# A change to a kernel

A Trainium2 kernel in raw Bass. Each change is traced through the code before it is run; then its result is given, and at the end why.

## The inputs

From the reference program:

~~~python
kernel_name = 'mk_gnn_resnorm_d4_gnn_r8_4827f5'
~~~

The reference program's inputs, by name, type and shape:

~~~text
x: float32 [1250, 768]
src: int32 [20000]
dst: int32 [20000]
edge_type_34: int32 [20000]
edge_weight1: float32 [20000, 1]
L0_gnn_W_ah: float32 [768, 768]
L0_gnn_b_ah: float32 [768]
L0_gnn_W0: float32 [768, 768]
L0_gnn_a_src0: float32 [4, 192]
L0_gnn_a_dst0: float32 [4, 192]
L0_gnn_b0: float32 [768]
L0_gnn_W1: float32 [768, 768]
L0_gnn_a_src1: float32 [4, 192]
L0_gnn_a_dst1: float32 [4, 192]
L0_gnn_b1: float32 [768]
L0_gnn_W2: float32 [768, 768]
L0_gnn_a_src2: float32 [4, 192]
L0_gnn_a_dst2: float32 [4, 192]
L0_gnn_b2: float32 [768]
L0_gnn_W_out: float32 [2304, 768]
L0_gnn_b_out: float32 [768]
L1_gnn_W: float32 [768, 768]
L1_gnn_b: float32 [768]
L2_gnn_W: float32 [64, 64]
L2_gnn_attn_l: float32 [1, 12, 64]
L2_gnn_attn_r: float32 [1, 12, 64]
L2_gnn_W_res: float32 [64, 64]
L3_gnn_W_rel: float32 [34, 768, 768]
L3_gnn_W_root: float32 [768, 768]
L3_gnn_b_rgcn: float32 [768]
L3_gnn_W_gcn: float32 [768, 768]
L3_gnn_b_gcn: float32 [768]
~~~

## The kernel

This version passes the check below. Parts that the changes do not touch are left out, as marked.

~~~python
from contextlib import ExitStack, contextmanager
import concourse.bass as bass
from concourse import mybir
F32 = mybir.dt.float32
F32R = mybir.dt.float32r
BF16 = mybir.dt.bfloat16
I32 = mybir.dt.int32
U16 = mybir.dt.uint16
ALU = mybir.AluOpType
ACT = mybir.ActivationFunctionType
AX = mybir.AxisListType.X
P = 128
N = 1250
NT = (N + P - 1) // P
NP = NT * P
D = 768
KC = D // P
HALF = D // 2
E = 20000
EP, ET = 125, 160
R = 34
RT = (E + R * (P - 1)) // P + 1
GT = 4
BG = (E + NT * (GT * P - 1)) // (GT * P)
BT = BG * GT
CW = NP + R
REC = 4
NONE = -1.0e30
SLOPE = 0.2
EPS_LN = 1e-5
# ... lines 31 to 36 stand in the diff
    def __call__(self, ins):
        ins.then_inc(self.sem, 1)
        self.k += 1
        self.eng.wait_ge(self.sem, self.base + self.k)
    def count(self, ins):
        ins.then_inc(self.sem, 1)
        self.k += 1
    def wait(self):
        self.eng.wait_ge(self.sem, self.base + self.k)
    def carry(self):
        self.eng.sem_inc(self.carrier, 1)
    @contextmanager
    def loop(self, times, per):
        start = self.base + self.k
        with self.eng.Fori(0, times) as i:
            self.base, self.k = start + i * per, 0
            yield i
            assert self.k == per, (self.k, per)
        self.base, self.k = start + times * per, 0
def build(nc, a, out):
    ctx = ExitStack()
    with ctx:
        def sb(name, shape, dt=F32):
            return ctx.enter_context(nc.sbuf_tensor(name, shape, dt))
        def sem(name):
            return ctx.enter_context(nc.semaphore(name))
# ... lines 63 to 73 left out
        msg_d = dram("msg_d", (RT * P, D))
        relrec_d = dram("relrec_d", (P * RT, 2), I32)
# ... lines 76 to 83 left out
        relrec = sb("relrec", [P, (RT + 2) * 2], I32)
        drec = sb("drec", [P, BT * REC])
        tile_rel = sb("tile_rel", [1, RT], I32)
        group_dst = sb("group_dst", [1, BG], I32)
# ... lines 88 to 91 left out
        invs = sb("invs", [P, RT])
        with nc.sbuf_tensor("mask1", [P, NT * NP], BF16) as mask1, nc.sbuf_tensor("work", [P, WORK], F32) as work, \
             nc.sbuf_tensor("hbuf", [P, NT * (D + 12)], F32) as hbuf:
            pass
        with nc.sbuf_tensor("xsplit7", [P, 8 * D], F32R) as xsplit7:
# ... lines 97 to 99 left out
        wsplit = sb("wsplit", [P, 4 * KC * D], F32R)
        wplain = sb("wplain", [P, KC * D])
        hsplit = sb("hsplit", [P, NT * (D + 12)], F32R)
        ps = ctx.enter_context(nc.psum_tensor("ps", [P, 8, 512], F32))
        psf = ps[:, :, :].rearrange("p b n -> p (b n)")
# ... lines 105 to 109 left out
        class Carve:
            def __init__(self, region, size):
                self.region, self.size, self.at = region, size, 0
            def __call__(self, n, dt=F32, parts=P):
# ... lines 114 to 117 left out
                return v if dt is F32 else v.bitcast(dt)
        def tile_rows(j):
            return N - j * P if isinstance(j, int) and j == NT - 1 else P
# ... lines 121 to 133 left out
        class Dense:
            def __init__(self, name, rows, weights, w_at, rows_at, xt_at, bias=None, bias_at=None, beside=None, split=None, single=False, pieces=1):
# ... lines 136 to 148 left out
                K, nw = self.K, 16 * (self.K * pieces + (bias is not None))
# ... lines 150 to 155 left out
            def weight(self, c):
                return self.w_at[c // KC][:, c % KC, :] if isinstance(self.w_at, list) else self.w_at[:, c, :]
            def load(self, sp, parts=None):
                for r in range(self.K) if parts is None else parts:
                    sp.dma_start(self.w_at[r] if isinstance(self.w_at, list) else self.w_at[:, r * KC:(r + 1) * KC, :],
                                 self.w[r].rearrange("(c p) n -> p c n", p=P)).then_inc(self.w_in, 16)
                if self.bias is not None and (parts is None or 1 in parts):
# ... lines 163 to 165 left out
            def stream_tile(self, sp, j, u, rows=None):
# ... lines 167 to 170 left out
                if self.beside is not None:
                    sp.wait_ge(self.emptied, self.b["emptied"] + j + 1)
                    sp.dma_start(self.beside[1][0:n, u, :], self.beside[0][bass.ds(j * P, n), :]).then_inc(self.beside[2][u], 16)
            def stream(self, sp, first=0, last=NT // 2):
# ... lines 175 to 177 left out
                if last > 1:
                    with sp.Fori(0, NT // 2 - 2) as i:
# ... lines 180 to 183 left out
            def multiply(self, pe):
# ... lines 185 to 189 left out
                pe.wait_ge(self.w_in, self.b[self.pick] + 16 * (K * self.pieces + (self.bias is not None)))
                def turn(i, u, r):
# ... lines 192 to 196 left out
                    for c in range(KC):
                        last = pe.transpose(ps[:, 2 * (q % 2) + c // 3, (c % 3) * P:(c % 3 + 1) * P],
                                            self.rows_at[:, u, r, c * P:(c + 1) * P], ident[:, :])
                    last.then_inc(self.turned, 1)
                def times(i, u):
# ... lines 202 to 204 left out
                    if self.split is not None:
# ... lines 206 to 208 left out
                    for h in range(2):
                        o = ps[:, 4 + 2 * u + h, 0:HALF]
                        if self.split is not None:
                            for q, (x, w) in enumerate(((xhi, whi), (xhi, wlo), (xlo, whi))):
                                for c in range(KC):
                                    last = pe.matmul(o, x[:, u, c * P:(c + 1) * P], w[:, c * D + h * HALF:c * D + (h + 1) * HALF],
                                                     start=(q == 0 and c == 0), stop=(q == 2 and c == KC - 1))
                            continue
                        for c in range(K * KC):
                            last = pe.matmul(o, self.xt_at[:, u, c, :], self.weight(c)[:, h * HALF:(h + 1) * HALF],
                                             start=(c == 0), stop=(c == K * KC - 1 and self.bias is None))
                        if self.bias is not None:
                            last = pe.matmul(o, ones[0:1, :], self.bias_at[:, h * HALF:(h + 1) * HALF],
                                             start=False, stop=True)
                    last.then_inc(self.product, 1)
                if K == 1:
                    turn(0, 0, 0)
                    turn(0, 1, 0)
                    with pe.Fori(0, NT // 2 - 1) as i:
# ... lines 228 to 232 left out
                else:
                    with pe.Fori(0, NT // 2) as i:
# ... lines 235 to 238 left out
            def multiply_single(self, pe, between):
# ... lines 240 to 243 left out
                def turn(j):
                    pe.wait_ge(self.rows_in[j % 2], self.b["rows_in"] + 16 * (j // 2 + 1))
                    for c in range(KC):
                        last = pe.transpose(ps[:, c // 3, (c % 3) * P:(c % 3 + 1) * P], self.rows_at[:, j % 2, 0, c * P:(c + 1) * P],
                                            ident[:, :])
                    last.then_inc(self.turned, 1)
                def times(j):
                    pe.wait_ge(self.emptied, self.b["emptied"] + j + 2)
                    for h in range(2):
                        o = ps[:, 2 + h, 0:HALF]
                        for c in range(KC):
                            last = pe.matmul(o, self.xt_at[:, j % 2, c, :], self.weight(c)[:, h * HALF:(h + 1) * HALF],
                                             start=(c == 0), stop=(c == KC - 1 and self.bias is None))
                        if self.bias is not None:
                            last = pe.matmul(o, ones[0:1, :], self.bias_at[:, h * HALF:(h + 1) * HALF], start=False, stop=True)
                    last.then_inc(self.product, 1)
                turn(0)
                pe.wait_ge(self.w_in, self.b[self.pick] + 16 * (1 + (self.bias is not None)))
# ... lines 262 to 267 left out
            def take(self, act, i, u, col=None, step=None):
                K, j = self.K, 2 * i + u
                act.wait_ge(self.product, self.b["product"] + j + 1)
                for r in range(K):
                    q = K * u + r
                    act.wait_ge(self.turned, self.b["turned"] + 2 * K + 2 * K * i + q + 1)
                    if col is None:
                        ins = act.activation(self.xt_at[:, u, r * KC:(r + 1) * KC, :].rearrange("p (a b) n -> p a (b n)", a=2),
                                             ps[:, 0:2, 0:HALF] if self.single else ps[:, 2 * (q % 2):2 * (q % 2) + 2, 0:HALF], ACT.Copy)
                    else:
                        for c in range(KC):
                            ins = act.activation(self.xt_at[:, u, r * KC + c, :],
                                                 ps[:, 2 * (q % 2) + c // 3, (c % 3) * P:(c % 3 + 1) * P],
                                                 ACT.Relu, bias=col[:, r * KC + c:r * KC + c + 1])
                    if self.split is not None and col is None:
                        ins = act.activation(halves(self.split[2][:, u, :]), ps[:, 2 * (q % 2):2 * (q % 2) + 2, 0:HALF], ACT.Copy)
                    elif self.split is not None:
                        step(ins)
                        ins = act.activation(self.split[2][:, u, :], self.xt_at[:, u].rearrange("p c n -> p (c n)"), ACT.Copy)
                    ins.then_inc(self.taken, 1)
            def split_weights(self, v, step):
# ... lines 289 to 292 left out
                step(v.tensor_tensor(wlo, w, whi.bitcast(F32), ALU.subtract))
                v.sem_inc(s_w, 1)
            def low_rows(self, v, i, u):
# ... lines 296 to 298 left out
                v.tensor_tensor(xlo[:, u, :], self.xt_at[:, u].rearrange("p c n -> p (c n)"), xhi[:, u, :].bitcast(F32), ALU.subtract)\
                 .then_inc(s_x, 1)
            def take_and_empty(self, act, loop, per, empty, before=None):
                for u in range(2):
                    self.take(act, 0, u)
                with loop(NT // 2 - 1, per) as i:
                    if before is not None:
# ... lines 306 to 311 left out
            def psum(self, u):
                if self.single:
                    return ps[:, 2:4, 0:HALF]
                return ps[:, 4 + 2 * u:6 + 2 * u, 0:HALF]
        norm_var, norm_root = sem("norm_var"), sem("norm_root")
        class Norm:
# ... lines 318 to 322 left out
            def vector(self, v, step, z, j):
                st = small[:, 0:12].rearrange("p (a n) -> p a n", a=2)
                mv = small[:, 12:14]
                step.count(v.bn_stats(st[:, 0, :], z[:, 0:HALF]))
                step(v.bn_stats(st[:, 1, :], z[:, HALF:D]))
                step.carry()
                step(v.bn_aggr(mv, st))
                v.tensor_scalar(small[:, 14:15], mv[:, 1:2], EPS_LN, None, ALU.add).then_inc(self.var, 1)
                v.wait_ge(self.root, self.b + j + 1)
                step(v.reciprocal(small[:, 16:17], small[:, 15:16]))
                step(v.tensor_scalar(z, z, mv[:, 0:1], small[:, 16:17], ALU.subtract, ALU.mult))
# ... lines 334 to 349 left out
        padt, owners = c1(R, I32), c1(RT, parts=1)
# ... lines 351 to 356 left out
        padrel = ct[:, 0:4 * RT].bitcast(I32)
        paddst = hbuf[:, 0:BT * REC].rearrange("p (k c) -> p k c", c=REC)
# ... lines 359 to 372 left out
        PREFIX = [(0, 0, R, 7, RT, RT), (1, R, NT, 7 + (GT - 1).bit_length(), BT, BG)]
        def project(v, step, h, vecs, prod, lr_heads, j, HN):
            for vec, dest in zip(vecs, lr_heads):
                pr = prod.rearrange("p (h c) -> p h c", h=HN)
                step(v.tensor_tensor(pr, h, vec.rearrange("p (h c) -> p h c", h=HN), ALU.mult))
                step(v.tensor_reduce(dest[:, :, bass.ds(j, 1)].rearrange("p h j -> p (h j)"), pr, AX, ALU.add))
# ... lines 379 to 403 left out
        def act_phase1(act, step):
# ... lines 405 to 414 left out
            W_AH.take_and_empty(act, step.loop, 2, empty_x1)
# ... lines 416 to 419 left out
            for u in range(2):
                step(act.activation(hv[u][:, :, 192], ones[:, 0:4], ACT.Copy))
            for l in range(3):
                act.sem_inc(W_H[l].emptied, 2)
                def empty_h(j, u, i):
# ... lines 425 to 427 left out
                    for b in range(2):
                        step.count(act.activation(hv[u][:, 2 * b:2 * b + 2, 0:192],
                                                  W_H[l].psum(u)[:, b, :].rearrange("p (h c) -> p h c", h=2), ACT.Copy))
# ... lines 431 to 434 left out
                W_H[l].take_and_empty(act, step.loop, 4, empty_h)
        WITH_TILE = 2
        def pe_phase1(pe):
            pe.wait_ge(s_const, 2)
            def offsets(j):
                if j == 1:
                    pe.wait_ge(s_rowsum, 1)
                    pe.matmul(ps[:, 4, HALF:HALF + R + NT], tri[0:EP, :], small[0:EP, 0:R + NT], start=True, stop=True)
                    pe.matmul(ps[:, 5, HALF:HALF + R + NT], ones[0:EP, :], small[0:EP, 0:R + NT], start=True, stop=True).then_inc(s_offs, 1)
# ... lines 444 to 452 left out
            with pe.Fori(0, (BG - WITH_TILE * NT) // 2) as i:
                for u in range(2):
                    pe_group(pe, 2 * i + WITH_TILE * NT + u, u)
            for k in range(BG - (BG - WITH_TILE * NT) % 2, BG):
                pe_group(pe, k, k % 2)
        def dve_phase1(v, step):
# ... lines 459 to 469 left out
            step(v.scalar_tensor_tensor(relpay[:, :, 1], fbuf[:, 0, :], float(R), rec[:, :, 2], ALU.mult, ALU.add))
            for g, b0, nb, _, _, _ in PREFIX:
                key = rec[:, :, 2] if g == 0 else fbuf[:, 1, :]
                for b in range(nb):
                    step.count(v.tensor_scalar(marks[g][:, b * ET:(b + 1) * ET], key, float(b), None, ALU.is_equal))
                step.wait()
                step(v.tensor_tensor_scan(scans[g], marks[g], marks[g], 0.0, ALU.add, ALU.max))
# ... lines 477 to 479 left out
                step(v.tensor_tensor(tot[:, 1:nb], last[:, 1:nb], last[:, 0:nb - 1], ALU.subtract))
            v.sem_inc(s_rowsum, 1)
            v.wait_ge(s_offs, 1)
            step(v.tensor_copy(offs, ps[:, 4:6, HALF:HALF + R + NT]))
            v.sem_inc(s_offtaken, 1)
            for g, b0, nb, shift, nt, units in PREFIX:
# ... lines 486 to 488 left out
                step(v.tensor_scalar(ti, offs[:, 1, b0:b0 + nb], float((1 << shift) - 1), None, ALU.add))
                step(v.tensor_scalar(ti, ti, shift, None, ALU.arith_shift_right))
                step(v.tensor_copy(tf, ti))
                step(v.tensor_tensor_scan(ef, tf, tf, 0.0, ALU.add, ALU.max))
                step(v.tensor_tensor(tf, ef, tf, ALU.subtract))
                step(v.scalar_tensor_tensor(rowoff, tf[0:EP], float(1 << shift), offs[0:EP, 0, b0:b0 + nb], ALU.mult, ALU.add))
                step(v.tensor_scalar(rowoff, rowoff, -1.0, None, ALU.add))
                step(v.tensor_tensor(rowoff[:, 1:nb], rowoff[:, 1:nb], last[:, 0:nb - 1], ALU.subtract))
                for b in range(nb):
                    o = marks[g][:, b * ET:(b + 1) * ET]
                    step.count(v.scalar_tensor_tensor(o, scan3[:, b, :], rowoff[:, b:b + 1], o, ALU.add, ALU.mult))
                step.wait()
                pos = rec[:, :, 3] if g == 0 else fbuf[:, 0, :]
                step(v.tensor_reduce(pos, marks[g].rearrange("p (b t) -> p t b", b=nb), AX, ALU.add))
# ... lines 503 to 505 left out
                step(v.scalar_tensor_tensor(addr[:, g, :], ibuf[:, 1, :], float(nt), ibuf[:, 0, :], ALU.mult, ALU.add))
            v.sem_inc(s_addr, 1)
            for g, b0, nb, shift, nt, units in PREFIX:
                owner, endf = owners[:, 0:units], ends[g]
                step(v.memset(owner, 0.0))
                for b in range(nb):
                    step(v.scalar_tensor_tensor(owner, iota[0:1, 0:units], endf[0:1, b:b + 1], owner, ALU.is_ge, ALU.add))
                step(v.tensor_scalar((tile_rel if g == 0 else group_dst)[:, :], owner, float(nb - 1), None, ALU.min))
# ... lines 514 to 522 left out
            for l in range(2):
                with step.loop(NT // 2, 8) as i:
# ... lines 525 to 531 left out
                    dve_compare(v, k + 1, (k + 1) % 2)
                    dve_add(v, step, k)
                    if k == WITH_TILE * j:
                        projected(2, j, j % 2)
            k0 = WITH_TILE * NT
            pairs = (BG - 1 - k0) // 2
            with step.loop(pairs, 2) as i:
                for u in range(2):
                    dve_compare(v, 2 * i + k0 + u + 1, 1 - u)
                    dve_add(v, step, 2 * i + k0 + u)
            for k in range(k0 + 2 * pairs, BG):
                if k + 1 < BG:
                    dve_compare(v, k + 1, (k + 1) % 2)
                dve_add(v, step, k)
        def pool_phase1(g, step):
            step(g.memset(ones[:, :], 1.0))
            g.sem_inc(s_const, 1)
            step(g.memset(ident[:, :], 0.0))
            step(g.affine_select(out=ident[:, :], in_=ident[:, :], compare_op=ALU.not_equal, fill=1.0,
                                 base=0, pattern=[[-1, P]], channel_multiplier=1))
            step(g.affine_select(out=tri[:, :], in_=ones[:, :], compare_op=ALU.is_gt, fill=0.0,
                                 base=0, pattern=[[1, P]], channel_multiplier=-1))
            step(g.iota(iota[:, :], [[1, NP]], base=0, channel_multiplier=0))
            g.sem_inc(s_const, 1)
# ... lines 556 to 561 stand in the diff
            step(g.memset(ct[:, :], 0))
            g.sem_inc(s_tables, 1)
            g.wait_ge(s_addr, 1)
            scatter(g, 1)
            g.dma_start(drec[:, :], dstrec_d.rearrange("(p k) c -> p (k c)", p=P)).then_inc(s_recs, 16)
            scatter(g, 0)
            step(g.memset(relrec[:, 2 * RT:], 0))
            g.dma_start(relrec[:, 0:2 * RT], relrec_d.rearrange("(p k) c -> p (k c)", p=P)).then_inc(s_recs, 16)
            g.wait_ge(s_recs, 32)
        def scatter(g, which):
            before = 0 if which == 1 else 16 * (ET // WAYS)
            for t in range(ET):
                w = t % WAYS
                if before or t >= WAYS:
                    g.wait_ge(s_scat[w], before + 16 * (t // WAYS))
                g.indirect_dma_start(out=(relrec_d, dstrec_d)[which],
                                     out_offset=bass.IndirectOffsetOnAxis(addr[:, which, t:t + 1], 0),
                                     in_=(relpay[:, t, :], rec[:, t, :])[which], in_offset=None).then_inc(s_scat[w], 16)
            for w in range(WAYS):
                g.wait_ge(s_scat[w], before + 16 * (ET // WAYS))
        c2 = Carve(hbuf, NT * (D + 12))
        oh_t = c2(2 * GT * P, BF16).rearrange("p (u n) -> p u n", u=2 * GT)
        oh_s = c2(2 * GT * CW, BF16).rearrange("p (u n) -> p u n", u=2 * GT)
        s_oh = sem("onehots")
# ... lines 586 to 588 left out
        def group_loop(fori, group):
            with fori(BG // 2) as i:
                for u in range(2):
                    group(2 * i + u, u)
            if BG % 2:
                group(BG - 1, 0)
        def dve_compare(v, k, u):
            v.wait_ge(s_ctp, k + 1)
            slots = slice(GT * u, GT * (u + 1))
            dr = drec3[:, bass.ds(GT * k, GT), :]
            v.tensor_tensor(oh_t[:, slots, :], iota[:, 0:P].unsqueeze(1).to_broadcast([P, GT, P]),
                            dr[:, :, 1].unsqueeze(2).to_broadcast([P, GT, P]), ALU.is_equal)
            v.tensor_tensor(oh_s[:, slots, NP:CW], iota[:, 0:R].unsqueeze(1).to_broadcast([P, GT, R]),
                            dr[:, :, 2].unsqueeze(2).to_broadcast([P, GT, R]), ALU.is_equal)
            for w in range(GT):
                one = drec3[:, bass.ds(GT * k + w, 1), :].rearrange("p k c -> p (k c)")
                v.tensor_scalar(oh_s[:, GT * u + w, 0:NP], iota[:, :], one[:, 0:1], None, ALU.is_equal).then_inc(s_oh, 1)
        def dve_add(v, step, k):
            if isinstance(k, int) and k == 0:
# ... lines 608 to 611 left out
            step(v.tensor_tensor(c, counted, c, ALU.add))
            v.sem_inc(s_cta, 1)
        def pe_group(pe, k, u):
            pe.wait_ge(s_cta, k + 2)
            for w in range(GT):
                pe.wait_ge(s_oh, GT * k + w + 1)
                for n0 in range(0, CW, 512):
                    n1 = min(n0 + 512, CW)
                    last = pe.matmul(counted[:, n0:n1], oh_t[:, GT * u + w, :], oh_s[:, GT * u + w, n0:n1],
                                     start=(w == 0), stop=(w == GT - 1))
# ... lines 622 to 633 left out
        def dve_phase3(v, step):
# ... lines 635 to 638 left out
            with step.loop(NT // 2, 8) as i:
                for u in range(2):
# ... lines 641 to 644 left out
                    step(v.tensor_tensor(dg, dg, ident[:, :], ALU.add))
# ... lines 646 to 648 left out
                    step(v.tensor_reduce(deg[:, bass.ds(j, 1)], row, AX, ALU.add))
# ... lines 650 to 653 left out
        def pe_phase3(pe):
            pe.sem_inc(s_cturn, 2)
            with pe.Fori(0, NT // 2) as i:
# ... lines 657 to 663 left out
        def act_phase3(act):
            def row(j, u):
                act.wait_ge(s_cturn, j + 1)
                act.wait_ge(s_rused, j + 1)
                act.activation(crow[:, u, :], ct[:, bass.ds(j * CW, NP)], ACT.Copy).then_inc(s_row, 1)
            def turned(j, u):
                act.wait_ge(s_cturn, j + 3)
                act.activation(cnt3[:, :, bass.ds(j * P, P)], psf[:, u * 2048:u * 2048 + NP].rearrange("p (s n) -> p s n", n=P), ACT.Copy)\
                   .then_inc(s_cout, 1)
            act.sem_inc(s_cout, 2)
            act.wait_ge(s_cta, 2 + BG)
            row(0, 0)
            with act.Fori(0, NT // 2 - 1) as i:
# ... lines 677 to 686 left out
        class Attention:
# ... lines 688 to 716 left out
            def sp(self, sp, n, ahead=None):
                _, o_dram, load_from = self.layers[n]
                if load_from is not None:
                    sp.dma_start(hbuf[:, 0:NT * (D + self.HN)].rearrange("p (j n) -> p j n", j=NT),
                                 load_from.rearrange("(j p) n -> p j n", p=P)).then_inc(self.s_in_, 16)
                if ahead is not None:
# ... lines 723 to 725 left out
                with sp.Fori(0, self.HN) as h:
# ... lines 727 to 730 left out
            def pool(self, g, step, n):
# ... lines 732 to 736 left out
                with g.Fori(0, HN // 2) as i:
# ... lines 738 to 757 left out
                if self.narrow:
                    features(1, 1)
                    with g.Fori(0, HN // 2 - 1) as i:
# ... lines 761 to 765 left out
                else:
                    with g.Fori(0, HN) as i:
                        next_head(i + 1)
            def dve(self, v, step, n):
# ... lines 770 to 776 left out
                with step.loop(HN // 2, 2 * (NT + 1)) as i:
                    for u in range(2):
# ... lines 779 to 781 left out
                        for j in range(NT):
                            step(v.tensor_tensor_reduce(self.p[0][:, 0:N], self.mask[:, j, 0:N], psf[:, u * 1536:u * 1536 + N], 1.0, NONE,
                                                        ALU.add, ALU.max, self.mh[:, j:j + 1]))
# ... lines 785 to 791 left out
                step(v.tensor_tensor(M, M, y, ALU.add))
                step(v.tensor_tensor(y, M, Rr, ALU.add))
                step(v.scalar_tensor_tensor(M, y, SLOPE, y, ALU.mult, ALU.max))
                step.count(v.tensor_tensor(R1, Rr, M, ALU.subtract))
                step.count(v.scalar_tensor_tensor(R2, Rr, SLOPE, M, ALU.mult, ALU.subtract))
# ... lines 797 to 801 left out
                def T(i, g):
# ... lines 803 to 809 left out
                    v.scalar_tensor_tensor(self.t[g % 2], self.R1b[hh], l, self.t2[g % 2], ALU.add, ALU.max)\
# ... lines 811 to 816 left out
                def evict(i, hh):
# ... lines 818 to 822 left out
                    if not (isinstance(h, int) and H0 + h == 0):
                        v.wait_ge(self.s_stored, 16 * (H0 + h))
                    acc = ps[:, self.b0:self.b0 + self.banks, 0:self.tpb * (C + 1)].rearrange("p b (t c) -> p b t c", c=C + 1)
                    den = self.den.rearrange("p (b t) -> p b t", b=self.banks)
                    step(v.tensor_scalar(den, acc[:, :, :, C], TINY, None, ALU.add if HN == 4 else ALU.max))
# ... lines 828 to 846 left out
                if HN > 4:
                    with step.loop(HN // 2 - 2, 6) as i:
# ... lines 849 to 851 left out
            def pe(self, pe, n):
# ... lines 853 to 862 left out
                with pe.Fori(0, HN // 2) as i:
# ... lines 864 to 874 left out
                if self.layers[n][2] is not None:
                    pe.wait_ge(self.s_in_, 16 * (n + 1))
                def turn_back(h):
                    pe.wait_ge(self.s_aggfree, h + 2)
                    if not isinstance(h, int) or h:
                        pe.wait_ge(self.s_out, h)
                    for dt in range(NT):
                        b, t = divmod(dt, self.tpb)
                        last = pe.transpose(ps[:, self.b0 + b, t * (C + 1):(t + 1) * (C + 1)], self.flat[:, dt * P:(dt + 1) * P],
                                            ident[0:C + 1, 0:C + 1])
                    last.then_inc(self.s_turned, 1)
                def pair(i, first=False):
                    for g in range(2 * NT):
# ... lines 888 to 899 left out
                        else:
                            hs = hbuf[:, bass.ds(h * (C + 1) + s * (D + HN), C + 1)]
                            for dt in range(NT):
                                b, t = divmod(dt, self.tpb)
                                last = pe.matmul(ps[:, self.b0 + b, t * (C + 1):(t + 1) * (C + 1)], self.p[g % 2][:, dt * P:(dt + 1) * P],
# ... lines 905 to 914 left out
                with pe.Fori(0, HN // 2 - 1) as i:
# ... lines 916 to 918 left out
            def act(self, act, step, n):
                H0 = self.HN * n
                def rows_out(hh, k, head):
                    act.wait_ge(self.s_bcC, 2 * (H0 + n + head) + k + 1)
                    act.activation((self.R1b, self.R2b)[k][hh], psf[:, 0:N], ACT.Copy).then_inc(self.s_rb, 1)
# ... lines 924 to 934 left out
                def sums_out(h):
                    act.wait_ge(self.s_agg, 2 + NT * (h + 1))
                    if not isinstance(h, int) or h:
                        act.wait_ge(self.s_turned, h)
                    act.activation(self.flat, psf[0:self.C + 1, 1536:1536 + NP], ACT.Copy).then_inc(self.s_aggfree, 1)
# ... lines 940 to 956 left out
                if self.HN > 4:
                    with act.Fori(0, self.HN // 2 - 2) as i:
# ... lines 959 to 965 left out
        def gather_inverses(g, first, last):
            for k in range(first, last):
                g.indirect_dma_start(out=invs[:, k:k + 1], out_offset=None, in_=inv_d,
                                     in_offset=bass.IndirectOffsetOnAxis(relrec[:, 2 * k + 1:2 * k + 2], 0)).then_inc(s_invs, 16)
        EARLY = 100
        def store_tiles(g, step, ready, slots, dst, stored, before=0):
            def store(j, u):
                g.wait_ge(ready, before + j + 1)
                step.carry()
                n = tile_rows(j) if dst is out else P
                g.dma_start(dst[bass.ds(j * P, n), :], slots[0:n, u, :]).then_inc(stored[u], 16)
            with g.Fori(0, NT // 2 - 1) as i:
# ... lines 978 to 997 left out
        for l in range(3):
            whi4, wlo4 = (wsplit[:, (2 * (l % 2) + k) * KC * D:(2 * (l % 2) + k + 1) * KC * D] for k in range(2))
# ... lines 1000 to 1034 left out
        def dve_wout(v, step):
            def split(l, c):
# ... lines 1037 to 1039 left out
                step(v.tensor_copy(wsplit[:, at:at + D], w))
                step(v.tensor_tensor(wsplit[:, at + KC * D:at + KC * D + D], w, wsplit[:, at:at + D].bitcast(F32), ALU.subtract))
# ... lines 1042 to 1045 left out
            for l in range(3):
# ... lines 1047 to 1050 left out
                for j in range(NT):
# ... lines 1052 to 1059 left out
                    step(v.tensor_tensor(halves(z), d.psum(j % 2), halves(z), ALU.add))
# ... lines 1061 to 1063 left out
                    if l == 2:
                        v.wait_ge(s_x4s[j % 2], 16 * (j // 2 + 1))
                        step(v.scalar_tensor_tensor(z, z, 0.0, x4s[:, j % 2, :], ALU.max, ALU.add))
# ... lines 1067 to 1078 left out
        class Convolution:
            def __init__(self, turn, rows, weight, bias, x_dram, out_dram):
                self.bias, self.out_dram, self.n = bias, out_dram, turn
                whi, wlo, glo = (wsplit[:, 0:KC * D], wsplit[:, KC * D:2 * KC * D], wsplit[:, 2 * KC * D:2 * KC * D + NT * D])
# ... lines 1083 to 1088 left out
                self.col, self.col_lo = ([wsplit[:, (2 * k + u) * NP:(2 * k + u + 1) * NP].rearrange("p (s n) -> p s n", s=NT)
# ... lines 1090 to 1102 left out
            def sp(self, sp):
                self.dense.stream(sp)
                sp.dma_start(self.brow, self.bias.partition_broadcast(P)).then_inc(self.s_b_in, 16)
                with sp.Fori(0, NT // 2) as i:
# ... lines 1107 to 1110 left out
            def act(self, act, step):
                d = self.dense
                def empty(j, u, i):
                    act.wait_ge(d.product, d.b["product"] + j + 3)
                    act.activation(halves(self.g[:, bass.ds(j * D, D)]), d.psum(u), ACT.Copy, scale=dinv[:, bass.ds(j, 1)])\
                       .then_inc(self.s_ghi, 1)
                d.take_and_empty(act, step.loop, 0, empty)
                def column(j, u):
                    act.wait_ge(self.s_agg, self.at2 + j + 1)
                    act.activation(self.col[u], cnt3[:, :, bass.ds(j * P, P)], ACT.Copy).then_inc(self.s_cols, 1)
                for u in range(2):
                    column(u, u)
                with act.Fori(0, NT // 2 - 1) as i:
# ... lines 1124 to 1128 left out
            def pe(self, pe):
# ... lines 1130 to 1132 left out
                with pe.Fori(0, NT // 2) as i:
                    for u in range(2):
# ... lines 1135 to 1137 left out
                        for h in range(2):
                            for q, (x, g) in enumerate(((self.col, self.g), (self.col, self.g_lo), (self.col_lo, self.g))):
                                for s in range(NT):
                                    last = pe.matmul(ps[:, 2 * u + h, 0:HALF], x[u][:, s, :],
                                                     g[:, s * D + h * HALF:s * D + (h + 1) * HALF],
                                                     start=(q == 0 and s == 0), stop=(q == 2 and s == NT - 1))
                        last.then_inc(self.s_agg, 1)
            def dve(self, v, step):
# ... lines 1146 to 1149 left out
                def low_g(j, u):
                    v.wait_ge(self.s_ghi, self.at + j + 1)
                    step(v.scalar_tensor_tensor(halves(self.g_lo[:, bass.ds(j * D, D)]), d.psum(u), dinv[:, bass.ds(j, 1)],
                                                halves(self.g[:, bass.ds(j * D, D)].bitcast(F32)), ALU.mult, ALU.subtract))
# ... lines 1154 to 1156 left out
                with step.loop(NT // 2 - 1, 2) as i:
# ... lines 1158 to 1163 left out
                def low_column(j, u):
                    v.wait_ge(self.s_cols, self.at + j + 1)
                    v.tensor_tensor(self.col_lo[u], cnt3[:, :, bass.ds(j * P, P)], self.col[u].bitcast(F32), ALU.subtract)\
# ... lines 1167 to 1170 left out
                def pair(i, first=False, last=False):
                    for u in range(2):
# ... lines 1173 to 1177 left out
                        step(v.scalar_tensor_tensor(halves(z), ps[:, 2 * u:2 * u + 2, 0:HALF], dinv[:, bass.ds(j, 1)],
                                                    halves(self.brow), ALU.mult, ALU.add))
                        v.wait_ge(self.x_in[u], 8 * self.at + 16 * (i + 1))
                        step(v.tensor_tensor(z, z, self.xs[:, u, :], ALU.add))
# ... lines 1182 to 1187 left out
                with step.loop(NT // 2 - 2, 2 * (2 + Norm.VSTEPS)) as i:
# ... lines 1189 to 1209 left out
        def sp_heads(sp):
# ... lines 1211 to 1216 left out
            with sp.Fori(0, NT // 2) as i:
# ... lines 1218 to 1221 left out
        def dve_heads(v, step):
            v.wait_ge(s_vecs, 128)
            with step.loop(NT // 2, 8) as i:
# ... lines 1225 to 1229 left out
        def pe_heads(pe):
# ... lines 1231 to 1234 left out
            with pe.Fori(0, NT // 2) as i:
                for u in range(2):
                    pe.wait_ge(s_rows5[u], 16 * (i + 1))
                    for c in range(KC):
                        last = pe.transpose(ps[:, 2 * u + c // 3, (c % 3) * P:(c % 3 + 1) * P], rows5[:, u, c * P:(c + 1) * P], ident[:, :])
                    last.then_inc(s_turn5, 1)
                for u in range(2):
                    pe.wait_ge(s_take5, 2 * i + u + 1)
                    for hf in range(2):
                        pe.wait_ge(s_free5, 2 * (2 * i + u) + hf + 1)
                        for c in range(3):
                            last = pe.matmul(ps[:, 4 + 2 * hf + c // 2, (c % 2) * 2 * P:(c % 2 + 1) * 2 * P],
                                             xt5[:, u, 3 * hf + c, :], wbd, start=True, stop=True)
                        last.then_inc(s_prod5, 1)
        def act_heads(act, step):
# ... lines 1250 to 1252 left out
            with step.loop(NT // 2, 4) as i:
                for u in range(2):
# ... lines 1255 to 1257 left out
                    act.activation(xt5[:, u].rearrange("p (a b) n -> p a (b n)", a=2), ps[:, 2 * u:2 * u + 2, 0:HALF], ACT.Copy)\
                       .then_inc(s_take5, 1)
                for u in range(2):
                    j = 2 * i + u
                    act.wait_ge(s_res5[u], 16 * (i + 1))
                    for hf in range(2):
                        act.wait_ge(s_prod5, 2 * j + hf + 3)
                        for b, n in ((0, 2), (1, 1)):
                            blocks = ps[:, 4 + 2 * hf + b, 0:n * 2 * P].rearrange("p (c k m) -> p c k m", k=2, m=P)
                            head = 6 * hf + 4 * b
                            act.activation(hbuf[:, bass.ds(j * (D + 12) + head * 65, 65 * 2 * n)].rearrange("p (c h m) -> p c h m", h=2, m=65)[:, :, :, 0:64],
                                           blocks[:, :, 0, :].rearrange("p c (h m) -> p c h m", h=2), ACT.Copy)
                            ins = act.activation(res5[:, u, head * 64:head * 64 + n * P].rearrange("p (c m) -> p c m", m=P),
                                                 blocks[:, :, 1, :], ACT.Copy)
# ... lines 1272 to 1287 left out
        def sp_join(sp):
            W_ROOT.load(sp)
            def parts(j, u, i):
                if not isinstance(i, int) or i:
# ... lines 1292 to 1296 left out
            with sp.Fori(0, NT // 2 - 1) as i:
# ... lines 1298 to 1303 left out
        def dve_join(v, step):
            with step.loop(NT // 2, 2 * (2 + Norm.VSTEPS)) as i:
                for u in range(2):
                    z = in6[0][:, u, :]
                    v.wait_ge(s_in6[u], 48 * (i + 1))
                    step(v.tensor_tensor(z, z, in6[1][:, u, :], ALU.add))
                    step(v.scalar_tensor_tensor(z, z, 0.0, in6[2][:, u, :], ALU.max, ALU.add))
                    norm6.vector(v, step, z, 2 * i + u)
                    v.sem_inc(s_ready6, 1)
        whi7, wlo7 = wsplit[:, 0:2 * KC * D], wsplit[:, 2 * KC * D:4 * KC * D]
        GW = XW = 4
# ... lines 1315 to 1319 left out
        xhi7, xlo7 = (xsplit7[:, k * XW * D:(k + 1) * XW * D].rearrange("p (u n) -> p u n", u=XW) for k in range(2))
# ... lines 1321 to 1323 left out
        s_wrel, s_msgst = sem("wrel_in"), two("messages_stored")
        s_gath = [sem(f"rows_gathered{u}") for u in range(GW)]
        s_turn7, s_take7, s_prod7, s_emp7, s_lo7 = (sem(n) for n in ("turned7", "taken7", "product7", "emptied7", "low_parts7"))
        s_split7 = sem("weights_split7")
        s_rootout = sem("root_out")
        def sp_rel(sp):
            sp.wait_ge(W_ROOT.product, W_ROOT.all_products)
            with sp.Fori(0, R) as r:
                sp.wait_ge(s_split7, r + 1)
                sp.dma_start(wplain[:, :].rearrange("p (c n) -> p c n", c=KC),
                             a["L3_gnn_W_rel"].rearrange("r (c p) n -> r p c n", p=P)[bass.ds(r, 1)].rearrange("r p c n -> (r p) c n"))\
                  .then_inc(s_wrel, 16)
        def dve_rel(v, step):
            v.sem_inc(s_split7, 1)
            with step.loop(R // 2, 2 * KC) as i:
                for u in range(2):
                    r = 2 * i + u
                    last = v.value_load(end_rel[0:1, bass.ds(r, 1)], min_val=0, max_val=RT)
                    v.wait_ge(s_wrel, 16 * (r + 1))
                    v.wait_ge(s_prod7, last + 2)
                    for c in range(KC):
                        at = u * KC * D + c * D
                        w = wplain[:, c * D:(c + 1) * D]
# ... lines 1347 to 1352 stand in the diff
                    g.wait_ge(s_turn7, k - GW + 1)
                g.indirect_dma_start(out=rows7[:, k % GW, 0, :], out_offset=None, in_=x3_d,
                                     in_offset=bass.IndirectOffsetOnAxis(relrec[:, 2 * k:2 * k + 1], 0)).then_inc(s_gath[k % GW], 16)
            def low(k):
                g.wait_ge(s_take7, k + 1)
                g.tensor_tensor(xlo7[:, k % XW, :], xt7[:, k % 2].rearrange("p c n -> p (c n)"), xhi7[:, k % XW, :].bitcast(F32),
                                ALU.subtract).then_inc(s_lo7, 1)
            g.wait_ge(W_ROOT.turned, W_ROOT.all_turned)
            for k in range(GW):
                gather(k)
            for k in range(RT):
                if k + GW < RT:
                    gather(k + GW)
                low(k)
            for u in range(GW):
                g.wait_ge(s_gath[u], 16 * len(range(u, RT, GW)))
        def pe_rel(pe):
            W_ROOT.multiply(pe)
            pe.wait_ge(s_rootout, 1)
            pe.sem_inc(s_prod7, 2)
            def turn(u, gathers, k):
                pe.wait_ge(s_gath[u % GW], 16 * gathers)
                if not isinstance(k, int) or k >= 2:
                    pe.wait_ge(s_take7, k - 1)
                for c in range(KC):
                    last = pe.transpose(ps[:, 2 * (u % 2) + c // 3, (c % 3) * P:(c % 3 + 1) * P], rows7[:, u % GW, 0, c * P:(c + 1) * P], ident[:, :])
                last.then_inc(s_turn7, 1)
            def messages(k, u):
# ... lines 1381 to 1385 left out
                for h in range(2):
                    for q, (x, w) in enumerate(((xhi7, whi7), (xhi7, wlo7), (xlo7, whi7))):
                        for c in range(KC):
                            last = pe.matmul(ps[:, 4 + 2 * (u % 2) + h, 0:HALF], x[:, u, c * P:(c + 1) * P],
                                             w[:, bass.ds(base + (c * D + h * HALF), HALF)],
# ... lines 1391 to 1394 left out
            whole = (RT - 2) // GW
            with pe.Fori(0, whole) as i:
# ... lines 1397 to 1399 left out
            for k in range(whole * GW, RT):
                if k + 2 < RT:
                    turn(k + 2, (k + 2) // GW + 1, k + 2)
                messages(k, k % GW)
        def act_rel(act, step):
# ... lines 1405 to 1407 left out
            def empty(j, u, i):
                act.wait_ge(W_ROOT.product, W_ROOT.b["product"] + j + 3)
                step(act.activation(halves(hbuf[:, bass.ds(j * D, D)]), W_ROOT.psum(u), ACT.Copy))
                act.sem_inc(W_ROOT.emptied, 1)
            norms(0)
            W_ROOT.take_and_empty(act, step.loop, 2, empty, before=norms)
            act.sem_inc(s_rootout, 1)
            def take(k, u):
                act.wait_ge(s_turn7, k + 1)
                if not isinstance(k, int) or k >= 2:
                    act.wait_ge(s_lo7, k - 1)
                if not isinstance(k, int) or k >= XW:
                    act.wait_ge(s_prod7, k - 1)
                step.count(act.activation(xt7[:, u % 2].rearrange("p (a b) n -> p a (b n)", a=2),
                                          ps[:, 2 * (u % 2):2 * (u % 2) + 2, 0:HALF], ACT.Copy))
                step(act.activation(halves(xhi7[:, u % XW, :]), ps[:, 2 * (u % 2):2 * (u % 2) + 2, 0:HALF], ACT.Copy))
                act.sem_inc(s_take7, 1)
            def store(k, u, stores):
                act.wait_ge(s_prod7, k + 3)
                act.wait_ge(s_msgst[u % 2], 16 * stores)
                step(act.activation(halves(msg7[:, u % 2, :]), ps[:, 4 + 2 * (u % 2):6 + 2 * (u % 2), 0:HALF], ACT.Copy,
# ... lines 1429 to 1431 left out
            act.sem_inc(s_emp7, 2)
            for u in range(2):
                act.sem_inc(s_msgst[u], 16)
            for k in range(2):
                take(k, k)
            take(2, 2)
            for k in range(2):
                store(k, k, 1)
                take(k + 3, k + 3)
            whole = (RT - 5) // XW
            with step.loop(whole, 3 * XW) as i:
                for u in range(XW):
                    k = XW * i + u + 2
                    store(k, u + 2, 2 * i + 1 + (u + 2) // 2)
                    take(k + 3, u + 5)
            for k in range(whole * XW + 2, RT):
                store(k, k, k // 2 + 1)
                if k + 3 < RT:
                    take(k + 3, k + 3)
            for u in range(2):
                act.wait_ge(s_msgst[u], 16 * (RT // 2 + 1))
        UP = 4
        c8 = Carve(work, WORK)
# ... lines 1455 to 1462 stand in the diff
            g.wait_ge(s_idx8, 1)
            for k in range(BG):
                if k >= UP:
                    g.wait_ge(s_sum8, k - UP + 1)
# ... lines 1467 to 1483 stand in the diff
            with pe.Fori(0, BG // UP - 1) as i:
                for u in range(UP):
# ... lines 1486 to 1493 stand in the diff
                v.tensor_tensor(sel8[:, GT * u:GT * (u + 1), :], iota[:, 0:P].unsqueeze(1).to_broadcast([P, GT, P]),
                                drec3[:, bass.ds(GT * k, GT), 1].unsqueeze(2).to_broadcast([P, GT, P]), ALU.is_equal).then_inc(s_sel8, 1)
            def add(k, u):
                b = v.value_load(group_dst[0:1, bass.ds(k, 1)], min_val=0, max_val=NT - 1)
                v.wait_ge(s_sum8, k + 1)
# ... lines 1499 to 1514 stand in the diff
        def sp_h1(sp):
            sp.dma_start(h1_d.rearrange("(j p) n -> p j n", p=P), hbuf[:, 0:NT * D].rearrange("p (j n) -> p j n", j=NT)).then_inc(s_h1, 16)
            sp.wait_ge(s_h1, 16)
        block = ctx.enter_context(nc.Block())
        @block.sync
        def _(sp):
            sp_phase1(sp)
            sp.wait_ge(s_inv, 1)
            sp.dma_start(inv_d.rearrange("(j p r) c -> p j (r c)", p=P, r=R), inv).then_inc(s_invd, 16)
            sp.wait_ge(s_invd, 16)
            meet(sp)
            for l in range(3):
                att0.sp(sp, l, (lambda sp: [W_OUT[0].load_piece(sp, c) for c in range(KC)]) if l == 2 else None)
                meet(sp)
            sp_wout(sp)
            meet(sp)
            conv1.sp(sp)
            meet(sp)
            sp_heads(sp)
            meet(sp)
            att2.sp(sp, 0)
            meet(sp)
            sp_join(sp)
# ... lines 1538 to 1562 left out
            pe_rel(pe)
            meet(pe)
            pe_sum(pe)
            meet(pe)
            meet(pe)
            conv3.pe(pe)
            meet(pe)
        @block.scalar
        def _(act):
            step = Steps(act, act_step)
            act_phase1(act, step)
            act_phase3(act)
            meet(act)
            for l in range(3):
                att0.act(act, step, l)
                meet(act)
            act_wout(act, step)
            meet(act)
            conv1.act(act, step)
            meet(act)
            act_heads(act, step)
            meet(act)
            att2.act(act, step, 0)
# ... lines 1586 to 1591 stand in the diff
            meet(act)
        @block.vector
        def _(v):
            step = Steps(v, dve_step, dve_carrier)
            dve_phase1(v, step)
            dve_phase3(v, step)
            meet(v)
            for l in range(3):
                att0.dve(v, step, l)
                meet(v)
            dve_wout(v, step)
            meet(v)
            conv1.dve(v, step)
            meet(v)
            self_loops(v, step, ALU.subtract)
            dve_heads(v, step)
            meet(v)
            att2.dve(v, step, 0)
            meet(v)
            self_loops(v, step, ALU.add)
            v.sem_inc(W_ROOT.emptied, 2)
            dve_join(v, step)
            dve_rel(v, step)
# ... lines 1615 to 1621 left out
        def _(g):
# ... lines 1623 to 1630 left out
            gather_inverses(g, EARLY, RT)
            conv1.pool(g, step)
            g.wait_ge(s_invs, 16 * RT)
# ... lines 1634 to 1666 left out
~~~

## The check

Each version is built for the chip and then run in the instruction-level simulator with its race detector on. The run must end, and the outputs must be finite and agree with the reference within bounds. A version can fail by a data race, a semaphore race, a deadlock, NaN or inf, wrong values, a read of memory that it has not written, or a refusal by the build. The simulator fills memory that was never written with NaN and refuses most reads of bytes that still belong to an earlier tile.

## Change 1, to the kernel above

~~~diff
--- before.py
+++ after.py
@@ -31,6 +31,7 @@
 TINY = 1e-16
 WORK = 5 * KC * D
 WAYS = 8
+NO_ROW = 1 << 20
 class Steps:
     def __init__(self, eng, sem, carrier=None):
         self.eng, self.sem, self.base, self.k, self.carrier = eng, sem, 0, 0, carrier
@@ -556,6 +557,7 @@
             step(g.memset(padrel, 0))
             step(g.memset(paddst, 0.0))
             step(g.memset(paddst[:, :, 0:2], -1.0))
+            step(g.memset(paddst[:, :, 3:4], float(NO_ROW)))
             g.dma_start(relrec_d.rearrange("(p k) c -> p (k c)", p=P), padrel).then_inc(s_pads, 16)
             g.dma_start(dstrec_d.rearrange("(p k) c -> p (k c)", p=P), paddst.rearrange("p k c -> p (k c)")).then_inc(s_pads, 16)
             g.wait_ge(s_pads, 32)
@@ -1347,6 +1349,7 @@
                         step(v.tensor_copy(whi7[:, at:at + D], w))
                         ins = v.tensor_tensor(wlo7[:, at:at + D], w, whi7[:, at:at + D].bitcast(F32), ALU.subtract)
                     ins.then_inc(s_split7, 1)
+            v.memset(mg8.rearrange("p u n -> p (u n)"), 0.0)
         def pool_rel(g, step):
             def gather(k):
                 if k >= GW:
@@ -1455,8 +1458,11 @@
         mg8 = c8(UP * GT * D).rearrange("p (u n) -> p u n", u=UP * GT)
         assert c8.at <= 3 * KC * D
         c8(4 * KC * D - c8.at)
-        sel8 = c8(2 * GT * P).rearrange("p (u n) -> p u n", u=2 * GT)
         rows8 = c8(BT, I32)
+        HL = GT // 2
+        sel8 = wsplit[:, 0:2 * GT * P].rearrange("p (u n) -> p u n", u=2 * GT)
+        hi8, lo8 = (xsplit7[:, k * 2 * HL * D:(k + 1) * 2 * HL * D].rearrange("p (u n) -> p u n", u=2 * HL) for k in range(2))
+        s_hi8, s_lo8 = sem("message_high_parts"), sem("message_low_parts")
         s_g8 = [sem(f"messages_in{u}") for u in range(UP)]
         s_idx8, s_sel8, s_sum8, s_add8, s_h1 = (sem(n) for n in ("indices8", "selected8", "summed8", "added8", "h1_stored"))
         def pool_sum(g, step):
@@ -1467,17 +1473,25 @@
                 for w in range(GT):
                     t = GT * k + w
                     g.indirect_dma_start(out=mg8[:, GT * (k % UP) + w, :], out_offset=None, in_=msg_d,
-                                         in_offset=bass.IndirectOffsetOnAxis(rows8[:, t:t + 1], 0)).then_inc(s_g8[k % UP], 16)
+                                         in_offset=bass.IndirectOffsetOnAxis(rows8[:, t:t + 1], 0), bounds_check=RT * P - 1,
+                                         oob_is_err=False).then_inc(s_g8[k % UP], 16)
         def pe_sum(pe):
             def group(k, u, gathers):
                 pe.wait_ge(s_sel8, k + 1)
                 if not isinstance(k, int) or k >= 2:
                     pe.wait_ge(s_add8, k - 1)
                 pe.wait_ge(s_g8[u], 16 * GT * gathers)
-                for w in range(GT):
+                for w in range(HL):
                     for h in range(2):
-                        last = pe.matmul(ps[:, 2 * (u % 2) + h, 0:HALF], sel8[:, GT * (u % 2) + w, :],
-                                         mg8[:, GT * u + w, h * HALF:(h + 1) * HALF], start=(w == 0), stop=(w == GT - 1))
+                        pe.matmul(ps[:, 2 * (u % 2) + h, 0:HALF], sel8[:, GT * (u % 2) + w, :].bitcast(F32),
+                                  mg8[:, GT * u + w, h * HALF:(h + 1) * HALF], start=(w == 0), stop=False)
+                pe.wait_ge(s_lo8, k + 1)
+                for w in range(HL):
+                    for h in range(2):
+                        for part in (hi8, lo8):
+                            last = pe.matmul(ps[:, 2 * (u % 2) + h, 0:HALF], sel8[:, GT * (u % 2) + HL + w, :],
+                                             part[:, HL * (u % 2) + w, h * HALF:(h + 1) * HALF], start=False,
+                                             stop=(w == HL - 1 and part is lo8))
                 last.then_inc(s_sum8, 1)
             for k in range(UP):
                 group(k, k, 1)
@@ -1486,8 +1500,28 @@
                     group(UP * i + UP + u, u, i + 2)
             for k in range(BG // UP * UP, BG):
                 group(k, k % UP, k // UP + 1)
+        def act_sum(act):
+            def high(k, u, gathers):
+                act.wait_ge(s_g8[u], 16 * GT * gathers)
+                if not isinstance(k, int) or k >= 2:
+                    act.wait_ge(s_sum8, k - 1)
+                act.activation(hi8[:, HL * (u % 2):HL * (u % 2 + 1), :], mg8[:, GT * u + HL:GT * (u + 1), :], ACT.Copy).then_inc(s_hi8, 1)
+            for k in range(UP):
+                high(k, k, 1)
+            with act.Fori(0, BG // UP - 1) as i:
+                for u in range(UP):
+                    high(UP * i + UP + u, u, i + 2)
+            for k in range(BG // UP * UP, BG):
+                high(k, k % UP, k // UP + 1)
         def dve_sum(v, step):
             v.tensor_copy(rows8, drec3[:, :, 3]).then_inc(s_idx8, 1)
+            def low(k, u):
+                v.wait_ge(s_hi8, k + 1)
+                if not isinstance(k, int) or k >= 2:
+                    v.wait_ge(s_sum8, k - 1)
+                slots = slice(HL * (u % 2), HL * (u % 2 + 1))
+                v.tensor_tensor(lo8[:, slots, :], mg8[:, GT * u + HL:GT * (u + 1), :], hi8[:, slots, :].bitcast(F32), ALU.subtract)\
+                 .then_inc(s_lo8, 1)
             def select(k, u):
                 if not isinstance(k, int) or k >= 2:
                     v.wait_ge(s_sum8, k - 1)
@@ -1499,16 +1533,20 @@
                 t = halves(hbuf[:, bass.ds(b * D, D)])
                 step(v.tensor_tensor(t, ps[:, 2 * u:2 * u + 2, 0:HALF], t, ALU.add))
                 v.sem_inc(s_add8, 1)
+            def group(k, u):
+                low(k + 1, (u + 1) % UP)
+                add(k, u % 2)
+                select(k + 2, u % 2)
             for k in range(2):
                 select(k, k)
-            for k in range(2):
-                add(k, k)
-                select(k + 2, k)
-            with step.loop((BG - 4) // 2, 2) as i:
-                for u in range(2):
-                    add(2 * i + 2 + u, u)
-                    select(2 * i + 4 + u, u)
-            for k in range((BG - 4) // 2 * 2 + 2, BG):
+            low(0, 0)
+            whole = (BG - 2) // UP
+            with step.loop(whole, UP) as i:
+                for u in range(UP):
+                    group(UP * i + u, u)
+            for k in range(whole * UP, BG):
+                if k + 1 < BG:
+                    low(k + 1, (k + 1) % UP)
                 add(k, k % 2)
                 if k + 2 < BG:
                     select(k + 2, k % 2)
@@ -1586,6 +1624,7 @@
             meet(act)
             act_rel(act, step)
             meet(act)
+            act_sum(act)
             meet(act)
             meet(act)
             conv3.act(act, step)
~~~

### Trace

1. Hunks in order.
 - `NO_ROW = 1 << 20`: a constant.
 - `pool_phase1`: pad column 3 of `paddst` becomes 1048576.0.
 - `dve_rel`: a new `v.memset` of `mg8`, with no wait and no increment.
 - Carve: `sel8` moves from `work` to `wsplit` (F32R), `rows8` moves down, `hi8`/`lo8` sit in `xsplit7`, and semaphores `s_hi8`, `s_lo8` are new.
 - `pool_sum`: the gather takes `bounds_check=RT * P - 1, oob_is_err=False`.
 - `pe_sum`: two plain fp32 tiles, then two F32R tiles in high and low parts, in banks 2*(u%2)+h.
 - `act_sum`: new. `dve_sum`: `low`, `group` and new loops. The scalar block calls `act_sum`.

2. Constants. NT = 10, so BG = (20000 + 10·511)//512 = 49 and BT = 196. RT = 24318//128 + 1 = 190, so the bound is 24319. NO_ROW is exact in fp32 and exceeds it.

3. Pads. `step(g.memset(paddst[:, :, 3:4], ...))` waits before the DMA reads `paddst`. Scattered records overwrite the real slots. Pad gathers are skipped, so a pad partition keeps what its `mg8` slot held: zero from the memset, or an older finite message. Pad columns 0 and 1 hold -1.0, so the `is_equal` against `iota` selects nothing. The numbers hold if the memset lands before the gathers.

4. Is the memset ordered before the gathers? It increments nothing. The next printed DVE engine instruction with an increment is `v.tensor_copy(rows8, drec3[:, :, 3]).then_inc(s_idx8, 1)`, and GpSimd does `g.wait_ge(s_idx8, 1)` before any gather. The Trainium skill's PSUM page calls the VectorE queue strict FIFO, and `dve_compare` likewise covers `oh_t` with a later instruction's increment. The forward side is carried by `s_idx8`.

5. Carve sizes in units of D = 768 words. `work` is 5·6 = 30 D. `mg8` is 4·4 = 16 D, words 0 to 12287. `rows8` now starts at word 18432 and takes 196 words, inside the span `sel8` and `rows8` held before. `sel8` takes 1024 words of `wsplit`. `hi8` and `lo8` take 2·2·2 = 8 D, exactly `xsplit7`. All three are first written after the meet that ends the relation phase.

6. `pe_sum`, k = 0. Tiles w = 0, 1 use `sel8...bitcast(F32)` with fp32 `mg8`; only w = 0 has start, once per bank h. Then `pe.wait_ge(s_lo8, 1)`, and tiles 2, 3 add `hi8` and `lo8` with start False. Stop falls on the last low part. F32R meets F32R there, and the producers write F32R outputs. A 0/1 selector is exact, so no low part of it is needed.

7. Could the sum phase deadlock? DVE does select(0), select(1), low(0). low(0) needs `s_hi8` 1, which needs `s_g8[0]` 64, from four gathers that need no sum. group(0): low(1) needs `s_hi8` 2; add(0) needs `s_sum8` 1, and PE has `s_lo8` 1. low(2) needs `s_hi8` 3, and high(2) needs `s_sum8` 1, already met. Middle k = 20: low(21) needs high(21), which needs `s_sum8` 20, and add(19) has already waited for that. No cycle.

8. Last trips. `whole` = 47//4 = 11, so the loop covers k = 0..43, reaching low(44) and select(45). The tail 44..48 does low 45..48 and select 46..48. ACT: 4 + 11·4 + 1 = 49, the last with gathers = 13, against 13·64 = 832 on `s_g8[0]`. `step.loop(whole, UP)` matches one step per `add`.

9. Slot reuse. The gather for k waits for `s_sum8` k−3; PE's group k−4 had waited for `s_lo8`, and that for `s_hi8`, so all three readers are done. `hi8`/`lo8` slots wait for `s_sum8` k−1. `act_sum` stands between the same meets as `pe_sum`.

10. Back to the memset: are words 0..12287 of `work` idle when it runs? The last DVE iterations are r = 32, 33. For r = 33 DVE waits only `v.wait_ge(s_prod7, last + 2)`, with `last` the end count of an earlier relation, plus weights in `s_wrel`. After that split it goes directly to `v.memset(mg8...)`. It does not wait for the products of relation 33, nor for the final tiles. PE cannot even start relation 33 before this split increments `s_split7`.

11. In that window GpSimd gathers into `rows7`, PE transposes `rows7`, ACT writes `xt7` and `msg7`, and message stores read `msg7`. None of `s_turn7`, `s_take7` or `s_msgst` is waited on by DVE. If any of these buffers lies under `mg8`, nothing orders the writes.

12. Where do they lie? The defining lines are left out. By size, `rows7` is 4 D, `xt7` 2 D and `msg7` 2 D, and the join buffers `in6` in the same segment are 3·2 = 6 D: 14 D. In this phase `wplain` takes weights, `wsplit` is all `whi7`/`wlo7`, `xsplit7` is all `xhi7`/`xlo7`, and `hbuf` takes the root output (10 D of about 10.3). Large candidates left are `work` and `hsplit`; `hsplit` (10.2 D) is F32R and too small for all 14 D. An ordinary carve of `work` from 0 puts 14 D inside `mg8`'s 16 D. Staying clear of `mg8` would need a carve from 16 D up, for which the old code had no reason, since the sum phase began after a meet. The overlap is likely, not printed.

13. Weighing. The sum pipeline, bounds and slots close. The riskiest new access is the early memset: it lost the meet that used to separate `mg8`'s first write from the relation buffers, and no printed wait replaces it. The forecast is an unordered write against `rows7`/`xt7`/`msg7` traffic, a data race met before any wrong value. A layout with those buffers above word 12288 would let it pass.

Verdict before the run: it fails with a data race (chance of passing: 42 in 100).

### Result

The version failed with a data race.

~~~text
RaceCondition: Single-core race (core 0)
WRITE(work) without proper synchronization with prior op READ(wsplit) which is PE instruction #12743, but this WRITE is only synchronized with PE instructions through #12682.
Prior Instruction I-5354 :  PE Matmult out=[dt.float32@ps_set+3072:[[4096, 128], [1, 384]]] in=[dt.float32r@wsplit_set:R[PE_tmp_5274][[18432, 128], [1, 384]], dt.float32r@xsplit7_set+3840:[[6144, 128], [1, 128]]] start_tensor_calc=False stop_tensor_calc=False tile_size=(128, 128) tile_position=(0, 0) 
Current Instruction I-13995 : DVE Memset out=[dt.float32@work_set:[[23040, 128], [1, 12288]]] mode=Const constant=0 
~~~

## Trying a fix

Step 10 holds: DVE memset I-13995 waits for no later product; PE #12743 still reads `wsplit`, synchronized only through #12682. It needs the meet, then `s_idx8`. That `wsplit` shares bytes with `work` shows the same slip: `sel8`, moved to words 0-1023, likely lies under `mg8`, so it moves past it.

~~~diff
--- before.py
+++ after.py
@@ -1350,5 +1350,4 @@
                         ins = v.tensor_tensor(wlo7[:, at:at + D], w, whi7[:, at:at + D].bitcast(F32), ALU.subtract)
                     ins.then_inc(s_split7, 1)
-            v.memset(mg8.rearrange("p u n -> p (u n)"), 0.0)
         def pool_rel(g, step):
             def gather(k):
@@ -1461,5 +1460,5 @@
         rows8 = c8(BT, I32)
         HL = GT // 2
-        sel8 = wsplit[:, 0:2 * GT * P].rearrange("p (u n) -> p u n", u=2 * GT)
+        sel8 = wsplit[:, 3 * KC * D - 2 * GT * P:3 * KC * D].rearrange("p (u n) -> p u n", u=2 * GT)
         hi8, lo8 = (xsplit7[:, k * 2 * HL * D:(k + 1) * 2 * HL * D].rearrange("p (u n) -> p u n", u=2 * HL) for k in range(2))
         s_hi8, s_lo8 = sem("message_high_parts"), sem("message_low_parts")
@@ -1515,4 +1514,5 @@
                 high(k, k % UP, k // UP + 1)
         def dve_sum(v, step):
+            step(v.memset(mg8.rearrange("p u n -> p (u n)"), 0.0))
             v.tensor_copy(rows8, drec3[:, :, 3]).then_inc(s_idx8, 1)
             def low(k, u):
~~~

The meet puts the memset after every relation product, and `step` completes it before `s_idx8` admits the gathers. `sel8` takes `wsplit` words 12800 to 13823, past the 12288 of `mg8` and within the limit 3*KC*D. The one added step stands outside the loops, so their counts close. The likely layout of `wsplit` over `work` and a left-out use of those words remain the risk; a pass is likely. Chance of passing: 84 in 100.

The patched version passed the check.

The run confirms the patch as a whole; the patched version was not run on a chip. It cures the fault by placing the memset behind `meet`, and gives up the memset's overlap with the relation phase. `step` adds a wait before the copy into `rows8`. The `sel8` hunk was not run alone, so it is not proven; the try marked its exact overlap as likely, since it rests on left-out allocation lines.

## Why change 1 failed

The rule comes from the code. `work` is opened in a `with nc.sbuf_tensor(...)` block whose body is `pass`, so its 23040 words are free for `wsplit` (18432) and `wplain` (4608), which together have that size. Buffers with different names can therefore share bytes. Before the change `meet` stood between the last read of the weights and the first write of `mg8`.

For `sel8` the rule is that buffers live at the same time need disjoint bytes. One carve of `work` gave that before; a slice of `wsplit` does not know where the carve has placed `mg8`.

A chip is exposed too: the Trainium skill says engines run in parallel and order only by semaphores, so weights can be zeroed while being read (not run).

The trace in hindsight. Right outcome, partly wrong cause. Step 10 decided it: the memset follows the last split with no wait for relation 33's products. Step 12 is false: "Large candidates left are `work` and `hsplit`"; `work` was released and its bytes serve `wsplit` and likely `wplain`. Its "about 10.3" for `hbuf` is wrong as well: 7800/768 is about 10.2, and `hbuf` was released too, so its bytes likely serve `hsplit`, which has the same 7800 words. Step 13 names "`rows7`/`xt7`/`msg7` traffic", but the reported pair is memset against weight reads. Its "A layout with those buffers above word 12288 would let it pass" is false: the weights would still lie under the memset. Step 13's "The sum pipeline, bounds and slots close" is likely false: `sel8` at `wsplit` 0 to 1023 falls inside `mg8` slots 0 and 1 (words 0 to 1535) if both regions start together; the patched version starts it at 12800. The trace did not name that second fault. Where `rows7`, `xt7` and `msg7` lie stays open.

To carry over. When a change moves a first write ahead of a barrier or moves a buffer to another named tensor, work out which tensors were allocated over a region released by `with ...: pass`, and check every engine's last read and last write of those bytes.
